# A change to a kernel

A Trainium2 kernel in raw Bass. Each change is traced through the code before it is run; then its result is given, and at the end why.

## The inputs

From the reference program:

~~~python
kernel_name = 'mk_seq_preln_d1_jaxref_r4_f01435'
_drawn_inputs = setup_inputs
def setup_inputs(seed: int=0):
    np.random.seed(seed)
    _w = jnp.asarray
    def _L0_attn_setup():
        import jax, jax.numpy as jnp
        import numpy as np
        BLOCK_H = 32
        BLOCK_W = 32
        N_FEAT = 1024
        K_FEAT = 1024
        key = jax.random.key(seed)
        k1, k2, k3 = jax.random.split(key, 3)
        data = jax.random.normal(k1, (4, 256, K_FEAT), dtype=jnp.float32)
        weight = jax.random.normal(k2, (N_FEAT, K_FEAT), dtype=jnp.float32) * 0.02
        nb, kb = (N_FEAT // BLOCK_H, K_FEAT // BLOCK_W)
        block_pattern = jax.random.randint(k3, (nb, kb), 0, 2, dtype=jnp.int32)
        mask = jnp.repeat(jnp.repeat(block_pattern, BLOCK_H, axis=0), BLOCK_W, axis=1)
        return {'data': data, 'weight': weight, 'mask': mask}
    _L0_attn_in = _L0_attn_setup()
    def _L0_ffn_setup():
        import jax, jax.numpy as jnp
        import numpy as np
        TOP_K = 2
        key = jax.random.key(seed)
        k0, k1, k2 = jax.random.split(key, 3)
        B, S, D, H, E = (4, 512, 1024, 1024, 8)
        sc = 1.0 / np.sqrt(D).astype(np.float32)
        x = jax.random.normal(k0, (B, S, D), dtype=jnp.float32)
        W_gate = jax.random.normal(k1, (D, E), dtype=jnp.float32) * sc
        b_gate = jnp.zeros((E,), dtype=jnp.float32)
        W_e = jax.random.normal(k2, (E, D, H), dtype=jnp.float32) * sc
        b_e = jnp.zeros((E, H), dtype=jnp.float32)
        return {'x': x, 'W_gate': W_gate, 'b_gate': b_gate, 'W_e': W_e, 'b_e': b_e}
    _L0_ffn_in = _L0_ffn_setup()
    _d = {'L0_attn_data': _L0_attn_in['data'], 'L0_attn_weight': _L0_attn_in['weight'], 'L0_attn_mask': _L0_attn_in['mask'], 'L0_ffn_W_gate': _L0_ffn_in['W_gate'], 'L0_ffn_b_gate': _L0_ffn_in['b_gate'], 'L0_ffn_W_e': _L0_ffn_in['W_e'], 'L0_ffn_b_e': _L0_ffn_in['b_e']}
    _x0 = _d['L0_attn_data']
    _d['L0_attn_data'] = jax.random.normal(jax.random.fold_in(jax.random.key(seed), 1), (4, 512, 1024), dtype=_x0.dtype)
    del _x0
    return _d
def setup_inputs(seed=0):
    import zlib
    import numpy as np
    out = dict(_drawn_inputs(seed))
    spreads = {'L0_ffn_b_gate': (0.0, 0.1), 'L0_ffn_b_e': (0.0, 0.1)}
    factors = {}
    for name, (base, spread) in spreads.items():
        noise = np.random.default_rng([zlib.crc32(name.encode()), seed]).standard_normal(out[name].shape)
        drawn = base * np.exp(spread * noise) if base else spread * noise
        out[name] = jnp.asarray(drawn.astype(out[name].dtype))
    for name, factor in factors.items():
        out[name] = (out[name] * factor).astype(out[name].dtype)
    return out
~~~

## The kernel

This version passes the check below. Parts that the changes do not touch are left out, as marked.

~~~python
from contextlib import ExitStack
import concourse.bass as bass
from concourse import mybir
F32 = mybir.dt.float32
F32R = mybir.dt.float32r
F16 = mybir.dt.float16
BF16 = mybir.dt.bfloat16
I32 = mybir.dt.int32
U16 = mybir.dt.uint16
ALU = mybir.AluOpType
ACT = mybir.ActivationFunctionType
AX = mybir.AxisListType
P = 128
# ... lines 14 to 17 left out
def build(nc, data, weight, w_gate, b_gate, w_e, b_e, data_t, weight_t, mask_blocks, out):
    N_TOK, D = data.shape
    N_EXP, _, H = w_e.shape
    KT = D // P
    NB = N_TOK // P
    HALF = 512
    NH = H // HALF
    NT = D // P
    SUB = 32
    NSUB = D // SUB
    JB = N_TOK // P
# ... lines 29 to 35 stand in the diff
    N_LATE = N_BLOCKS - EARLY
    LAST = N_BLOCKS - 1
    assert (SNAP + 1) * P * TOP_K >= EARLY * P * N_EXP and SNAP < NB - 3
    assert D == 1024 and H == D and weight.shape == (D, D) and NC == P and N_EXP == 8
    HD = D // 2
    N_QUART = 4
    QUARTER = D // N_QUART
    ctx = ExitStack()
    with ctx:
        x2_rows = nc.dram_tensor("x2_rows", (N_TOK, D), F32, kind="Internal").ap()
        x2_planes = nc.dram_tensor("x2_planes", (N_TOK, 2 * D), U16, kind="Internal").ap()
        cursor = [(nc.sbuf_base + 63) // 64 * 64]
        def at(name, shape, dt, offset):
            return nc.alloc_sbuf_tensor_at(name, shape, dt, offset=offset)
        def sb(name, shape, dt):
            size = 1
            for s in shape[1:]:
                size *= s
            size *= 2 if dt == F16 else 4
            t = at(name, shape, dt, cursor[0])
            cursor[0] += (size + 31) // 32 * 32
            return t
        slot_base = cursor[0]
        slots = sb("slots", [P, 2, 2, KT, H], F32R)
        slot_bytes = 2 * KT * H * 4
        w_stage = at("w_stage", [P, NT, D], F32, slot_base)
        mask_stage = at("mask_stage", [P, NT, D], I32, slot_base + NT * D * 4)
        row_stage = at("row_stage", [P, NT, D], F32, slot_base + NT * D * 4)
        w0_stage = at("w0_stage", [P, KT, H], F32, slot_base + slot_bytes // 2)
        wT = at("wT", [P, 2, KT, D], F32R, slot_base + slot_bytes)
        raw_offset = cursor[0]
        raw = sb("raw", [P, 2, H], F32)
        bias_offset = cursor[0]
        planes = [at("planes_even", [P, 2, D], U16, raw_offset), at("planes_odd", [P, 2, D], U16, bias_offset + H * 4)]
        bias_slot = sb("bias_slot", [P, 2, H], F32)
        xb = sb("xb", [P, 2, D], F32)
        xr_offset = cursor[0]
        xr = sb("xr", [P, 2, D], F32)
        xT = sb("xT", [P, 2, 2, KT, P], F32R)
        x2 = sb("x2", [P, 2, D], F32)
# ... lines 76 to 78 left out
        tri = sb("tri", [P, P], F16)
        ones16 = sb("ones16", [P, P], F16)
        lane = sb("lane", [P, P], F16)
        own = sb("own", [P, N_EXP], F32)
        first_col = sb("first_col", [P, 1], F32)
        tri_e = sb("tri_e", [P, N_EXP, N_EXP], F32)
        upto = sb("upto", [P, N_EXP], F32)
        eminus = sb("eminus", [P, 2], F32)
        spare = sb("spare", [P, 1], F32)
        half_neg = sb("half_neg", [P, 1], F32)
# ... lines 89 to 102 stand in the diff
        foldedT = sb("foldedT", [P, QUARTER], F32)
        blocks_k = sb("blocks_k", [P, KT, NSUB], BF16)
        blocks_n = sb("blocks_n", [P, KT, P // SUB], F16)
        share4 = sb("share4", [P, FIRST, N_EXP], F32)
        logit4 = sb("logit4", [P, FIRST, N_EXP], F32)
        rank4 = sb("rank4", [P, FIRST, N_EXP], F32)
        chosen4 = sb("chosen4", [P, FIRST, N_EXP], F16)
        chosen_tok4 = sb("chosen_tok4", [P, FIRST, N_EXP], F32)
        pos_i4 = sb("pos_i4", [P, FIRST, N_EXP], I32)
        pos_r4 = sb("pos_r4", [P, FIRST, N_EXP], I32)
        pos_j4 = sb("pos_j4", [P, FIRST, N_EXP], I32)
        assert cursor[0] <= rows_b_offset + D * 4
        cursor[0] = end
# ... lines 116 to 125 left out
        low_bits = sb("low_bits", [P, N_EXP], I32)
        high_bits = sb("high_bits", [P, N_EXP], I32)
        bg = sb("bg", [P, N_EXP], F32)
        st = sb("st", [P, 2, 6], F32)
        mv = sb("mv", [P, 2, 2], F32)
        rs = sb("rs", [P, 2], F32)
        share = sb("share", [P, N_EXP], F32)
        logit = sb("logit", [P, N_EXP], F32)
        gt = sb("gt", [P, N_EXP, N_EXP], F32)
        eq = sb("eq", [P, N_EXP, N_EXP], F32)
        rank = sb("rank", [P, N_EXP], F32)
        chosen = sb("chosen", [P, N_EXP], F16)
        chosen_tok = sb("chosen_tok", [P, 2, N_EXP], F32)
        count = sb("count", [P, N_EXP], F32)
# ... lines 140 to 146 stand in the diff
        rows_a_offset = cursor[0]
        rows_a = sb("rows_a", [P, D], F32)
        eq4 = at("eq4", [P, FIRST, N_EXP, N_EXP], F32, rows_a_offset)
        gt4 = at("gt4", [P, FIRST, N_EXP, N_EXP], F32, rows_a_offset + FIRST * N_EXP * N_EXP * 4)
        count_max = sb("count_max", [P, 1], F32)
        is_max = sb("is_max", [P, N_EXP], F32)
        best = sb("best", [P, 1], F32)
        first = sb("first", [P, N_EXP], F32)
        first_no = sb("first_no", [P, 1], F32)
        others = sb("others", [P, N_EXP], F32)
        expert_at = sb("expert_at", [P, N_EXP], I32)
# ... lines 158 to 160 left out
        order_row = sb("order_row", [P, N_EXP, JB], F16)
        order_col = sb("order_col", [P, 1], F32)
        ahead = sb("ahead", [P, P], F16)
# ... lines 164 to 168 left out
        tok_early = sb("tok_early", [P, EARLY], I32)
        end, cursor[0] = cursor[0], xr_offset
# ... lines 171 to 173 left out
        act_c16 = sb("act_c16", [P, 2], F16)
        queueT = sb("queueT", [P, P], F32)
        pick = sb("pick", [P, N_LATE], F32)
        meta_in = sb("meta_in", [P, N_LATE + N_EXP], F16)
        empty = sb("empty", [P, N_LATE], F32)
        tok_of = sb("tok_of", [P, N_LATE], I32)
        e_of = sb("e_of", [P, N_LATE], I32)
        slot_of = sb("slot_of", [P, N_LATE], I32)
        ready_of = sb("ready_of", [P, N_LATE], I32)
        through = sb("through", [P, N_EXP], I32)
        pace = sb("pace", [P, KT // 2, N_EXP - 1], I32)
        turn_part = sb("turn_part", [P, KT // 2, N_EXP - 1], I32)
        turn_no = sb("turn_no", [P, KT // 2, N_EXP - 1], I32)
        tail_no = sb("tail_no", [P, KT // 2, N_EXP - 1], I32)
# ... lines 188 to 194 stand in the diff
            if t < FIRST:
                return w_stage[:, 2 + t, cols]
            return (xr[:, 0, cols], x2T[:].rearrange("p k t -> p (k t)")[:, cols], xr[:, 1, cols])[t % 3]
        def uses_of(ring, t):
            return len([u for u in range(FIRST, t) if u % 3 == ring])
        def raw_t(t):
            place = {2: 0, 3: 1, 4: 6, 5: 7}.get(t)
            return xb[:, t % 2, :] if place is None else w_stage[:, place, :]
        spread = row_hot[:].rearrange("p e r -> p (e r)").rearrange("p (r q) -> p r q", q=P)
        sum_row = raw[:, 1, :]
# ... lines 205 to 232 left out
        def sem(name):
            return ctx.enter_context(nc.semaphore(name))
        def even_odd(name):
            return [sem(name + "_even"), sem(name + "_odd")]
        s_first, s_const, s_vconst = sem("s_first"), sem("s_const"), sem("s_vconst")
        s_wg, s_bg = sem("s_wg"), sem("s_bg")
        s_spare = sem("s_spare")
        s_w = [sem(f"s_w{r}") for r in range(NT)]
        s_m = [sem(f"s_m{r}") for r in range(NT)]
        l_x, l_raw, l_bias = (even_odd(n) for n in ("l_x", "l_raw", "l_bias"))
        l_x0 = [sem(f"l_x0_{t}") for t in range(FIRST + 2)]
        l_xr0 = [sem(f"l_xr0_{t}") for t in range(FIRST)]
        l_x1f = sem("l_x1f")
        s_r = [sem(f"s_r{r}") for r in range(NT)]
        l_xr, l_x1 = ([sem(f"{n}_{i}") for i in range(3)] for n in ("l_xr", "l_x1"))
        l_w0 = [sem(f"l_w0_{kt}") for kt in range(KT)]
        l_x2, l_add = (even_odd(n) for n in ("l_x2", "l_add"))
        l_gather = [sem(f"l_gather{i}") for i in range(3)]
        l_planes_in = even_odd("l_planes_in")
        c_sum, c_blocks, c_blocks_n, c_wlo = sem("c_sum"), sem("c_blocks"), sem("c_blocks_n"), sem("c_wlo")
        c_spread, c_spread_n, c_repeat = sem("c_spread"), sem("c_spread_n"), sem("c_repeat")
        c_masked, c_whi, c_rows = sem("c_masked"), sem("c_whi"), sem("c_rows")
        c_diag, c_sums, c_srow = sem("c_diag"), sem("c_sums"), sem("c_srow")
        c_cor, c_sown, c_shift = sem("c_cor"), sem("c_sown"), sem("c_shift")
        c_top4, c_place = sem("c_top4"), sem("c_place")
        c_mean1, c_sq1, c_t1, c_xhi, c_xlo = sem("c_mean1"), sem("c_sq1"), sem("c_t1"), sem("c_xhi"), sem("c_xlo")
        c_mm, c_res, c_st2, c_ln2 = sem("c_mm"), sem("c_res"), sem("c_st2"), sem("c_ln2")
        c_rs1, c_rs2 = sem("c_rs1"), sem("c_rs2")
        c_prep, c_part, c_fold, c_gw = sem("c_prep"), sem("c_part"), sem("c_fold"), sem("c_gw")
        c_fold_out, c_unfold = sem("c_fold_out"), sem("c_unfold")
        c_gate, c_gated, c_logit = sem("c_gate"), sem("c_gated"), sem("c_logit")
        c_top, c_pos, c_hot, c_ids, c_queue = sem("c_top"), sem("c_pos"), sem("c_hot"), sem("c_ids"), sem("c_queue")
        c_tab_d, c_tab_p = sem("c_tab_d"), sem("c_tab_p")
        c_hi0, c_lo0, c_split = sem("c_hi0"), sem("c_lo0"), sem("c_split")
        c_turn, c_rhi, c_rlo, c_half = sem("c_turn"), sem("c_rhi"), sem("c_rlo"), sem("c_half")
        c_out, c_seed, c_bits = sem("c_out"), sem("c_seed"), sem("c_bits")
        c_first, c_pick = sem("c_first"), sem("c_pick")
        c_pace = sem("c_pace")
        c_planes, c_clear, l_turn = sem("c_planes"), sem("c_clear"), sem("l_turn")
        l_planes = even_odd("l_planes")
        c_tok_half = sem("c_tok_half")
        ST, TOP, PLACE, HOT, RS1, RS2, GATES = 3, 11, 4, 3, 2, 4, 5
        FIRST_KNOWN, FIRST_TOK = 4, 15
        HI0_AT = {10: (0,), 11: (1, 2), 12: (3,), 13: (4, 5), 14: (6,), 15: (7,)}
        GATHER_AT = NB - 2
        def by_dma(b):
            return b > EARLY + 2 and (b % 2 == 1 or b >= TAIL)
        def turns_of_pe(b):
            return len([c for c in range(1, b + 1) if not by_dma(c)])
# ... lines 282 to 291 stand in the diff
            return 3 if b % 2 == 1 else SPARE_RING
        def plane_rows_of(b):
            return len([c for c in range(1, b + 1) if by_dma(c) and c % 2 == b % 2])
# ... lines 295 to 302 stand in the diff
            return t - FIRST + 1
        def x_side(t):
            return psT[:, 0, :, :] if t == NB else raw_t(t).rearrange("p (k t) -> p k t", t=P)
        block = ctx.enter_context(nc.Block())
        NFIRST, NIDENT = 8, 5
        NCONST = 14
        NVCONST = 7
        WARM = (32, 24)
        PAIR = NT // NH
        @block.sync
        def _(eng):
            def load_x(t):
                if t in (2, 3, 4, 5):
                    eng.wait_ge(c_wlo, {2: 1, 3: 2, 4: 7, 5: 8}[t])
                elif t in (6, 7):
                    eng.wait_ge(c_xlo, t - 5)
                    eng.wait_ge(c_gate, t - 5)
                elif t >= 8:
                    eng.wait_ge(c_xlo, t - 1)
                    eng.wait_ge(c_gate, t - 1)
                landed = l_x0[t] if t < FIRST + 2 else l_x[t % 2]
                eng.dma_start(raw_t(t), data_t[t]).then_inc(landed, 16)
            def load_rows(t):
                if t < FIRST:
                    eng.wait_ge(c_wlo, 3 + t)
                elif t >= FIRST + 3:
                    eng.wait_ge(l_x1[t % 3], 16 * uses_of(t % 3, t))
                    eng.wait_ge(c_ln2, t - 2)
                landed = l_xr0[t] if t < FIRST else l_xr[t % 3]
                eng.dma_start(resid(t), data[t * P:(t + 1) * P, :]).then_inc(landed, 16)
# ... lines 333 to 348 left out
            def store_planes(t):
                eng.wait_ge(c_planes, t + 1)
# ... lines 351 to 386 left out
            def expert_of(place):
                return eng.value_load(expert_at[0:1, place:place + 1], min_val=0, max_val=N_EXP - 1)
# ... lines 389 to 410 left out
                eng.wait_ge(l_planes[p], 16 * (NB // 2))
            eng.wait_ge(c_sown, NH * (NB - FIRST))
            eng.wait_ge(c_sums, NH)
            eng.wait_ge(c_cor, NH * FIRST)
            for place in range(1, N_EXP):
                expert = expert_of(place)
                for kt in range(KT):
                    n = KT * (place - 1) + kt
                    if n >= 2:
                        eng.wait_ge(c_split, 2 * KT + 2 * (n - 1))
                    if kt % 2 == 0 and n > KT:
# ... lines 422 to 433 stand in the diff
                a, b = PASSES[i]
                for kt in range(KT):
                    last = eng.matmul(psum, xT[:, p, a, kt, :], moving(b, kt), start=(i == 0 and kt == 0 and not seeded),
                                      stop=(i == len(PASSES) - 1 and kt == KT - 1), skip_group_check=seeded)
                return last
            def products(psum, p, moving, seeded=False):
                for i in range(len(PASSES)):
                    last = one_pass(i, psum, p, moving, seeded)
                return last
            def w_half(n):
# ... lines 444 to 491 left out
            def enqueue(t):
# ... lines 493 to 495 left out
                for e in range(N_EXP):
                    last = eng.matmul(psQ[:, e * JB:(e + 1) * JB], row_hot[:, e, :], blk_tok[:, e, :],
                                      start=(t == 0 and e == 0), stop=(t == NB - 1), skip_group_check=True)
                last.then_inc(c_ids, 1)
# ... lines 500 to 511 left out
            def row_of_sums(n):
                eng.wait_ge(c_diag, PAIR * (n + 1))
                eng.wait_ge(c_res, NH + n + 1)
                eng.matmul(psT[:, 0, PAIR * n:PAIR * (n + 1), :].rearrange("p r n -> p (r n)"), ones[:],
                           diagonals[:, PAIR * n:PAIR * (n + 1), :].rearrange("p r n -> p (r n)"),
                           start=True, stop=True).then_inc(c_sums, 1)
            def gate(t):
# ... lines 519 to 522 left out
                for kt in range(KT):
                    q = kt % N_QUART
                    last = eng.matmul(psG[32 * q:32 * q + 32, 0:P], gates[:, kt, :], raw_t(t)[:, kt * P:(kt + 1) * P],
                                      start=(kt < N_QUART), stop=(kt >= KT - N_QUART))
                last.then_inc(c_gate, 1)
            def logits(t):
# ... lines 529 to 533 left out
                elif t > FIRST:
                    eng.wait_ge(c_top, TOP * (t - FIRST - 1) + 2)
                eng.matmul(psL4[:, t, :] if t < FIRST else psL, gated[:], fold, start=True, stop=True).then_inc(c_logit, 1)
# ... lines 537 to 635 left out
            last.then_inc(c_unfold, 1)
# ... lines 637 to 639 left out
            eng.matmul(psV, ones[:], fold_part[:], start=True, stop=True).then_inc(c_unfold, 1)
# ... lines 641 to 691 left out
            def transpose_rows(b):
                eng.wait_ge(l_gather[turns_of_pe(b) % 3], 16 * (turns_of_pe(b) // 3 + 1))
                if b == 0:
                    eng.wait_ge(c_sq1, NB)
                elif b == 1:
                    eng.wait_ge(c_xlo, NB + 1)
                elif b == 2:
                    eng.wait_ge(c_queue, 1)
                else:
                    eng.wait_ge(c_rhi, 2 * (b - 2))
                for kt in range(KT):
                    last = eng.transpose(psT[:, turn_bank(b), kt, :], rows_of(b, slice(kt * P, (kt + 1) * P)), ident[:])
                last.then_inc(c_t1 if b == 0 else c_turn, 1)
            eng.sem_inc(c_half, NH)
# ... lines 706 to 741 left out
            eng.wait_ge(c_rhi, 1)
# ... lines 743 to 754 left out
            for b in range(EARLY, N_BLOCKS):
                if b > EARLY and b + 1 < N_BLOCKS and not by_dma(b + 1):
                    transpose_rows(b + 1)
                s = eng.value_load(slot_of[0:1, b - EARLY:b - EARLY + 1], min_val=0, max_val=1)
                ready = eng.value_load(ready_of[0:1, b - EARLY:b - EARLY + 1], min_val=2 * KT, max_val=2 * KT * N_EXP)
                eng.wait_ge(c_rhi, 2 * b if by_dma(b) else 2 * b - 1)
                eng.wait_ge(c_split, ready)
                for n in range(NH):
                    cols = slice(n * HALF, (n + 1) * HALF)
# ... lines 764 to 773 left out
        def _(eng):
            def x_hi(t):
                if t == NB:
                    eng.wait_ge(c_t1, 1)
                elif t < FIRST + 2:
# ... lines 779 to 783 left out
                eng.activation(xT[:, t % 2, HI, :, :], x_side(t), ACT.Copy).then_inc(c_xhi, 1)
            def block_sums(c):
# ... lines 786 to 788 left out
                eng.activation(rows_a[:], mask_stage[:, c, :], ACT.Copy, accum_out=block_sum[:, c:c + 1]).then_inc(c_sum, 1)
# ... lines 790 to 792 left out
                eng.activation(blocks_k[:, c, :], diagonal[:], ACT.Copy, scale=block_sum[:, c:c + 1]).then_inc(c_blocks, 1)
            def w_hi(c):
                eng.wait_ge(c_masked, c + 1)
                eng.activation(wT[:, HI, c, :], w_stage[:, c, :], ACT.Copy).then_inc(c_whi, 1)
            def mean1(t):
# ... lines 798 to 807 left out
                eng.activation(junk(t), resid(t), ACT.Copy, scale=-1.0 / D, accum_out=minus_mean1[:, t:t + 1]).then_inc(c_mean1, 1)
# ... lines 809 to 817 left out
            def sum_diagonal(r):
                eng.wait_ge(c_rows, r + 1)
                eng.activation(diagonals[:, r, :], ident[:], ACT.Copy, scale=row_sum[:, r:r + 1]).then_inc(c_diag, 1)
            def copy_sums():
                eng.wait_ge(c_sums, NH)
                eng.activation(sum_row, psT[:, 0, :, :].rearrange("p k t -> p (k t)"), ACT.Copy).then_inc(c_srow, 1)
            def fold_out():
                eng.wait_ge(c_fold, 1)
                eng.activation(foldedT[:], psF, ACT.Copy).then_inc(c_fold_out, 1)
            def seed_mean(t, n):
# ... lines 828 to 831 left out
                eng.activation(psO[:, n, :], sum_row[:, n * HALF:(n + 1) * HALF], ACT.Copy,
                               scale=minus_mean1[:, t:t + 1]).then_inc(c_sown, 1)
            def gate_out(t):
                eng.wait_ge(c_gate, t + 1)
                if t > 0:
                    eng.wait_ge(c_logit, t)
                eng.activation(gated[:], psG[:, 0:P], ACT.Copy).then_inc(c_gated, 1)
            def split_planes(t):
# ... lines 840 to 842 left out
                elif t == 1:
                    eng.wait_ge(c_sums, NH)
                else:
                    eng.wait_ge(l_planes[t % 2], 16 * (t // 2))
                eng.activation(planes[t % 2][:], x2[:, t % 2, :].bitcast(U16).rearrange("p (d h) -> p h d", h=2), ACT.Copy).then_inc(c_planes, 1)
            def norm2(t):
                if t >= 2:
                    eng.wait_ge(l_x2[t % 2], 16 * (t // 2))
                    eng.wait_ge(c_planes, t - 1)
# ... lines 852 to 855 left out
            eng.activation(spread.rearrange("p r (g s) -> p (r g) s", s=SUB),
                           diagonal[:].unsqueeze(2).to_broadcast([P, NSUB, SUB]), ACT.Copy).then_inc(c_repeat, 1)
# ... lines 858 to 941 left out
            def seed_half(b, slot, n):
                cols = slice(n * HALF, (n + 1) * HALF)
# ... lines 944 to 951 left out
                eng.activation(psO[:, n, :], bias, ACT.Copy).then_inc(c_seed, 1)
            for i in range(LOOP, NB + 1):
# ... lines 954 to 966 left out
                if i < NB:
                    for kt in HI0_AT.get(i, ()):
                        eng.wait_ge(l_w0[kt], 16)
                        if kt == 0:
                            eng.wait_ge(l_x1f, 16 * FIRST)
                            eng.wait_ge(c_gate, FIRST + 2)
                            eng.wait_ge(c_xlo, FIRST + 2)
                            eng.wait_ge(c_ln2, FIRST)
                        eng.activation(slots[:, 0, HI, kt, :], w0_stage[:, kt, :], ACT.Copy).then_inc(c_hi0, 1)
                    gate_out(i)
                if i + 1 < NB:
                    stats1(i + 1)
                    seed_mean(i + 1, 0)
                if i < NB:
# ... lines 981 to 997 stand in the diff
            def rows_hi(b):
                eng.wait_ge(c_turn, turns_of_pe(b))
                if b >= 2:
                    eng.wait_ge(c_half, NH * b)
                else:
                    eng.wait_ge(c_mm, NH * NB)
                eng.activation(xT[:, b % 2, HI, :, :], psT[:, turn_bank(b), :, :], ACT.Copy).then_inc(c_rhi, 1)
                if b == 1:
                    eng.wait_ge(l_x1[1], 16 * uses_of(1, NB))
                else:
                    eng.wait_ge(c_rlo, b - 1)
                eng.activation(x2T[:], psT[:, turn_bank(b), :, :], ACT.Copy).then_inc(c_rhi, 1)
            def biases_of(b):
                if b < EARLY:
                    return None
                if b == EARLY:
                    eng.wait_ge(c_tab_d, 15)
                slot = eng.value_load(slot_of[0:1, b - EARLY:b - EARLY + 1], min_val=0, max_val=1)
                ready = eng.value_load(ready_of[0:1, b - EARLY:b - EARLY + 1], min_val=2 * KT, max_val=2 * KT * N_EXP)
                eng.wait_ge(c_split, ready)
                return slot
            eng.sem_inc(l_turn, 16)
            rows_hi(1)
            for b in range(N_BLOCKS):
                if 1 < b + 1 < N_BLOCKS and b != 1 and not by_dma(b + 1):
                    rows_hi(b + 1)
                if b + 1 < N_BLOCKS and by_dma(b + 1):
                    join_rows(b + 1)
                if b >= 2:
                    eng.wait_ge(l_add[b % 2], 16 * (b // 2))
                for n in range(NH):
                    eng.wait_ge(c_half, NH * (b + 1) + n + 1)
                    eng.activation(xb[:, b % 2, n * HALF:(n + 1) * HALF], psO[:, n, :], ACT.Relu,
                                   scale=1.0 / TOP_K).then_inc(c_out, 1)
                    if b + 1 < N_BLOCKS:
# ... lines 1033 to 1041 stand in the diff
        def _(eng):
            eng.wait_ge(s_first, NIDENT)
            eng.tensor_reduce(diagonal[:], ident[:].rearrange("p (q x) -> p x q", q=N_QUART), AX.X, ALU.add).then_inc(c_prep, 1)
            eng.memset(count[:], 0.0).then_inc(s_vconst, 1)
            eng.memset(two[:], float(TOP_K)).then_inc(s_vconst, 1)
            eng.memset(psF, 0.0).then_inc(s_vconst, 1)
            eng.memset(gates[:, :, 2 * N_EXP:], 0.0).then_inc(c_gw, 1)
            eng.wait_ge(s_const, NCONST - 1)
            eng.tensor_reduce(eminus[:, 0:1], upto[:], AX.X, ALU.add).then_inc(s_vconst, 1)
            eng.wait_ge(s_vconst, 4)
            eng.tensor_scalar(eminus[:, 1:2], eminus[:, 0:1], -1.0, 1.0, ALU.mult, ALU.add).then_inc(s_vconst, 1)
            eng.tensor_scalar(first_col[:], eminus[:, 0:1], float(P * JB), float(-P * JB * N_EXP), ALU.mult, ALU.add).then_inc(s_vconst, 1)
            eng.wait_ge(s_vconst, 6)
            eng.scalar_tensor_tensor(first_col[:], spare[:], float(P), first_col[:], ALU.mult, ALU.add).then_inc(s_vconst, 1)
            def stats2_half(t, n):
# ... lines 1057 to 1062 left out
                eng.bn_stats(st[:, n, :], resid(t, slice(n * HD, (n + 1) * HD))).then_inc(c_st2, 1)
# ... lines 1064 to 1072 left out
            def residual(t, n):
                cols = slice(n * HALF, (n + 1) * HALF)
# ... lines 1075 to 1079 left out
            def correct(t, n):
                cols = slice(n * HALF, (n + 1) * HALF)
# ... lines 1082 to 1087 left out
            def top2(t):
                g = group_of(t)
                base = TOP * (g - 1)
                eng.wait_ge(c_logit, t + 1)
# ... lines 1092 to 1120 left out
            def hots(t, pos_r, pos_j, toks):
                if t > 0:
                    eng.wait_ge(c_hot, HOT * t)
                    eng.wait_ge(c_ids, t)
                eng.tensor_tensor(blk_hot[:], lane[:, 0:JB].unsqueeze(1).to_broadcast([P, N_EXP, JB]),
                                  pos_j.unsqueeze(2).to_broadcast([P, N_EXP, JB]), ALU.is_equal).then_inc(c_hot, 1)
                eng.tensor_tensor(row_hot[:], lane[:].unsqueeze(1).to_broadcast([P, N_EXP, P]),
# ... lines 1128 to 1130 left out
            def take_places(t):
# ... lines 1132 to 1141 left out
                eng.tensor_tensor(pos_j[:], pos_i[:], high_bits[:], ALU.logical_shift_right).then_inc(c_place, 1)
# ... lines 1143 to 1148 left out
            def top2_first():
# ... lines 1150 to 1154 left out
                eng.wait_ge(c_logit, FIRST)
# ... lines 1156 to 1184 left out
            def places_first():
# ... lines 1186 to 1192 left out
                eng.tensor_tensor(pos_j4[:], pos_i4[:], high_bits[:].unsqueeze(1).to_broadcast(group4), ALU.logical_shift_right).then_inc(c_place, 1)
# ... lines 1194 to 1197 left out
            def read_queue():
                eng.wait_ge(c_ids, NB)
                eng.tensor_copy(queue[:], psQ).then_inc(c_queue, 1)
            def pick_first():
# ... lines 1202 to 1207 left out
                eng.scalar_tensor_tensor(first[:], lanes, float(-N_EXP), is_max[:], ALU.add, ALU.mult).then_inc(c_pick, 1)
# ... lines 1209 to 1211 left out
                eng.tensor_scalar(first_no[:], best[:], float(N_EXP), None, ALU.add).then_inc(c_first, 1)
# ... lines 1213 to 1219 left out
                eng.tensor_scalar(moved[:], first[:], first_no[:, 0:1], float(-JB), ALU.mult, ALU.mult).then_inc(c_first, 1)
                eng.wait_ge(c_first, 5)
                eng.scalar_tensor_tensor(moved[:, 0:1], first_no[:], float(JB), moved[:, 0:1], ALU.mult, ALU.add).then_inc(c_first, 1)
# ... lines 1223 to 1233 left out
                eng.tensor_scalar(late[:], order_col[:], float(EARLY), None, ALU.is_ge).then_inc(c_first, 1)
                eng.tensor_scalar(upto_place[:], lanes, float(N_EXP - 1), place[:, 0:1], ALU.subtract, ALU.is_ge).then_inc(c_first, 1)
            def early_tokens():
                eng.wait_ge(c_ids, SNAP + 1)
# ... lines 1238 to 1242 left out
                eng.tensor_scalar(tok_early[:], first_tok[:], -1.0, float(N_TOK), ALU.mult, ALU.add).then_inc(c_first, 1)
# ... lines 1244 to 1263 left out
            def gate_columns():
                eng.wait_ge(s_wg, 16)
                eng.tensor_reduce(wg_part[:], wg[:].rearrange("p k e -> p e k"), AX.X, ALU.add).then_inc(c_part, 1)
                eng.tensor_copy(gates[:, :, 0:N_EXP], wg[:]).then_inc(c_gw, 1)
            def fold_parts():
                eng.wait_ge(c_unfold, 1)
                folded = psU.rearrange("p (c q x) -> p q c x", q=N_QUART, x=32)[:, :, :, 0:N_EXP]
                eng.tensor_copy(gates[:, :, N_EXP:2 * N_EXP].rearrange("p (q c) e -> p q c e", q=N_QUART), folded).then_inc(c_gw, 1)
                eng.wait_ge(c_gw, 3)
                eng.tensor_reduce(fold_part[:], gates[:, :, N_EXP:2 * N_EXP].rearrange("p k e -> p e k"), AX.X, ALU.add).then_inc(c_part, 1)
            def fold_centre():
                eng.wait_ge(c_unfold, 2)
                eng.tensor_copy(wg_sum[:], psW).then_inc(c_gw, 1)
                eng.wait_ge(c_part, 2)
                eng.scalar_tensor_tensor(gates[:, :, N_EXP:2 * N_EXP], psV.unsqueeze(1).to_broadcast([P, KT, N_EXP]), -1.0 / D,
                                         gates[:, :, N_EXP:2 * N_EXP], ALU.mult, ALU.add).then_inc(c_gw, 1)
# ... lines 1280 to 1427 left out
            eng.scalar_tensor_tensor(tok_of[:], empty[:], float(N_TOK), psG[:, 64:64 + N_LATE], ALU.add, ALU.subtract).then_inc(c_tab_d, 1)
            eng.wait_ge(c_tab_p, 4)
            eng.tensor_scalar(e_of[:], psM[:, 0:N_LATE], float(N_EXP - 1), None, ALU.add).then_inc(c_tab_d, 1)
            eng.tensor_scalar(through[:], psM[:, N_LATE:], float(NH), float(NH * (1 + EARLY)), ALU.mult, ALU.add).then_inc(c_tab_d, 1)
            eng.wait_ge(c_tab_d, 12)
            eng.tensor_scalar(slot_of[:], e_of[:], 1, None, ALU.bitwise_and).then_inc(c_tab_d, 1)
            eng.tensor_scalar(ready_of[:], e_of[:], 1.0, float(2 * KT), ALU.add, ALU.mult).then_inc(c_tab_d, 1)
            for n in range(NH):
                eng.tensor_scalar(tok_half[:, n:n + 1], tok_col(LAST), float(NH), float(n), ALU.mult, ALU.add).then_inc(c_tok_half, 1)
            eng.wait_ge(c_mm, NH * NB)
            for kt in range(KT):
                if kt == KT - 1:
                    eng.wait_ge(l_bias[1], 16)
                split_chunk(1, kt)
            eng.wait_ge(c_tab_d, 15)
            for j in range(KT // 2):
                eng.scalar_tensor_tensor(pace[:, j, :], through[:, 0:N_EXP - 1], float(j), through[:, 1:N_EXP],
                                         ALU.add, ALU.min).then_inc(c_pace, 1)
            eng.wait_ge(c_pace, KT // 2)
            for j in range(KT // 2):
                eng.scalar_tensor_tensor(turn_no[:, j, :], through[:, 1:N_EXP], -2.0, pace[:, j, :],
# ... lines 1449 to 1455 stand in the diff
            eng.wait_ge(c_pace, KT + 4)
            eng.scalar_tensor_tensor(turn_part[:], turn_no[:], float(N_TURNS), tail_no[:], ALU.min, ALU.add).then_inc(c_pace, 1)
            eng.wait_ge(c_pace, KT + 5)
            eng.tensor_scalar(turn_no[:], turn_part[:], float(turns_of_dma(LAST)), 1.0, ALU.min, ALU.add).then_inc(c_pace, 1)
            eng.wait_ge(c_pace, KT + 6)
            eng.tensor_scalar(after_turn[:], turn_no[:], 16.0, None, ALU.mult).then_inc(c_pace, 1)
            for e in range(2, N_EXP):
                for kt in range(KT):
                    if kt % 2 == 0:
                        when = pace[0:1, kt // 2, e - 2:e - 1]
                        used = eng.value_load(when, min_val=NH, max_val=NH * (N_BLOCKS + 1))
                        eng.wait_ge(c_half, used)
                    if kt == KT - 1:
                        eng.wait_ge(l_bias[e % 2], 16 * (e // 2 + 1))
                    split_chunk(e, kt)
        @block.gpsimd
        def _(eng):
            eng.memset(ident[:], 0.0).then_inc(s_first, 1)
            eng.memset(group[:], 1.0).then_inc(s_first, 1)
# ... lines 1475 to 1509 left out
            def inverse_std1(t):
# ... lines 1511 to 1513 left out
                eng.tensor_scalar(rs[:, 0:1], squares1[:, t:t + 1], 1.0 / D, EPS, ALU.mult, ALU.add).then_inc(c_rs1, 1)
# ... lines 1515 to 1526 left out
                eng.tensor_scalar(drop, mean, -1.0, None, ALU.mult).then_inc(c_rs2, 1)
                eng.wait_ge(c_rs2, RS2 * t + 1)
                eng.tensor_tensor(inverse, rs[:, 1:2], half_neg[:], ALU.pow).then_inc(c_rs2, 1)
                eng.wait_ge(c_rs2, RS2 * t + 3)
                eng.tensor_scalar(shift, mean, inverse, -1.0, ALU.mult, ALU.mult).then_inc(c_rs2, 1)
            def gather_rows(b):
                if by_dma(b):
                    if turns_of_dma(b) == 1:
                        eng.wait_ge(c_clear, 1)
                        for p in range(2):
                            eng.wait_ge(l_planes[p], 16 * (NB // 2))
                    elif b == TAIL:
                        eng.wait_ge(c_clear, 2)
                    else:
                        eng.wait_ge(l_turn, 16 * (turns_of_dma(b - 2) + 1))
                    eng.indirect_dma_start(rows_of(b).bitcast(U16), None, x2_planes,
                                           bass.IndirectOffsetOnAxis(ap=tok_col(b), axis=0),
                                           bounds_check=N_TOK - 1, oob_is_err=False).then_inc(l_planes_in[b % 2], 16)
                    return
                if b == 3:
                    eng.wait_ge(c_t1, 1)
                elif b > 3:
                    eng.wait_ge(c_turn, turns_of_pe(b) - 3)
                known = (SNAP + 1) * P if b < EARLY else N_TOK
                eng.indirect_dma_start(rows_of(b), None, x2_rows[0:known, :],
                                       bass.IndirectOffsetOnAxis(ap=tok_col(b), axis=0),
                                       bounds_check=known - 1, oob_is_err=False).then_inc(l_gather[turns_of_pe(b) % 3], 16)
            for t in range(FIRST):
                inverse_std1(t)
# ... lines 1556 to 1580 left out
            def rows_lo(b):
                eng.wait_ge(c_rhi, 2 * b)
                eng.tensor_tensor(xT[:, b % 2, LO, :, :], x2T[:], xT[:, b % 2, HI, :, :].bitcast(F32), ALU.subtract).then_inc(c_rlo, 1)
            def add_rows(b):
                if b > 0:
                    eng.wait_ge(l_add[(b - 1) % 2], 16 * ((b - 1) // 2 + 1))
                eng.wait_ge(c_out, NH * (b + 1))
                eng.indirect_dma_start(out, bass.IndirectOffsetOnAxis(ap=tok_col(b), axis=0),
                                       xb[:, b % 2, :], None, bounds_check=N_TOK - 1, oob_is_err=False,
                                       compute_op=ALU.add).then_inc(l_add[b % 2], 16)
            halves_out = out.rearrange("t (n h) -> (t n) h", n=NH)
            def add_last_rows():
                b = LAST
                eng.wait_ge(l_add[(b - 1) % 2], 16 * ((b - 1) // 2 + 1))
                eng.wait_ge(c_tok_half, NH)
                for n in range(NH):
                    eng.wait_ge(c_out, NH * b + n + 1)
                    eng.indirect_dma_start(halves_out, bass.IndirectOffsetOnAxis(ap=tok_half[:, n:n + 1], axis=0),
                                           xb[:, b % 2, n * HALF:(n + 1) * HALF], None, bounds_check=NH * N_TOK - 1, oob_is_err=False,
                                           compute_op=ALU.add).then_inc(l_add[b % 2], 16)
# ... lines 1601 to 1603 left out
                eng.wait_ge(l_x1[p], 16 * uses_of(p, NB))
            for p in range(2):
                eng.wait_ge(l_x2[p], 16 * (NB // 2))
            eng.wait_ge(s_spare, 16)
            eng.wait_ge(c_tab_d, 11)
            gather_rows(2)
            gather_rows(3)
            eng.wait_ge(c_planes, NB)
            eng.memset(x2[:, 1, :], 0.0).then_inc(c_clear, 1)
            add_rows(0)
# ... lines 1614 to 1633 stand in the diff
    import concourse.bacc as bacc
    from concourse.bass_utils import run_bass_kernel_spmd
    nc = bacc.Bacc("TRN2", target_bir_lowering=False, num_devices=1)
    B, S, D = inputs["L0_attn_data"].shape
    arrays, args = {}, []
    for name in _INS:
        a = np.ascontiguousarray(inputs[name])
        if name == "L0_attn_data":
            a = a.reshape(B * S, D)
        if name == "L0_ffn_W_gate":
            a = np.ascontiguousarray(a.reshape(D // P, P, -1).transpose(1, 0, 2)).reshape(P, -1)
        arrays[name] = a
        args.append(nc.dram_tensor(name, a.shape, mybir.dt.from_np(a.dtype), kind="ExternalInput").ap())
    blocks = arrays["L0_attn_data"].reshape(-1, P, D // P, P)
    arrays["data_t"] = np.ascontiguousarray(blocks.transpose(0, 3, 2, 1)).reshape(-1, P, D)
    arrays["weight_t"] = np.ascontiguousarray(arrays["L0_attn_weight"].T)
    squares = np.asarray(inputs["L0_attn_mask"]).reshape(D // 32, 32, D // 32, 32)
    arrays["mask_blocks"] = np.ascontiguousarray(squares.transpose(2, 0, 1, 3)).reshape(D, D)
    for name in ("data_t", "weight_t", "mask_blocks"):
        args.append(nc.dram_tensor(name, arrays[name].shape, mybir.dt.from_np(arrays[name].dtype), kind="ExternalInput").ap())
    args.append(nc.dram_tensor("rows_out", (B * S + P, D), F32, kind="ExternalOutput").ap())
    build(nc, *args)
    r = run_bass_kernel_spmd(nc, [arrays], core_ids=[0])
    return r.results[0]["rows_out"][:B * S].reshape(B, S, D)
~~~

## The check

Each version is built for the chip and then run in the instruction-level simulator with its race detector on. The run must end, and the outputs must be finite and agree with the reference within bounds. A version can fail by a data race, a semaphore race, a deadlock, NaN or inf, wrong values, a read of memory that it has not written, or a refusal by the build. The simulator fills memory that was never written with NaN and refuses most reads of bytes that still belong to an earlier tile. The race detector takes semaphore waits and drains, with what follows from them, as order. Queue order serves between TensorE's matmuls and transposes, except in the row-tile case below; on another engine it does not order a compute instruction's write after an earlier compute instruction's read, whatever the distance. It also counts as data races, when nothing orders them, two engines on one PSUM bank and 32-partition quadrant, reads included; two matmuls from different row tiles of one tiling mode into one bank and quadrant; and two Pool instructions in which different Q7 cores both read or both write the same 16 partitions, the cores being counted from each operand's start partition. A wait on an engine's compute instruction covers its earlier compute instructions. Most reads of SBUF or PSUM bytes last written under another tensor's name are refused, padding included.

## Change 1, to the kernel above

~~~diff
--- before.py
+++ after.py
@@ -29,7 +29,7 @@
     NC = N_EXP * JB
     N_BLOCKS = (TOP_K * N_TOK + N_EXP * (P - 1)) // P
     EARLY = 2
-    TAIL = 24
+    TAIL = 6
     SNAP = 7
     FIRST = 4
     LOOP = 8
@@ -89,14 +89,17 @@
         wg = sb("wg", [P, KT, N_EXP], F32)
         wg_part = sb("wg_part", [P, N_EXP], F32)
         wg_sum = sb("wg_sum", [P, N_EXP], F32)
-        gates = sb("gates", [P, KT, 32], F32)
         diagonal = sb("diagonal", [P, NSUB], F32)
         fold = diagonal[:, 0:2 * N_EXP]
         off_group = sb("off_group", [P, P // SUB], F32)
         block_sum = sb("block_sum", [P, KT], F32)
         row_sum = sb("row_sum", [P, NT], F32)
+        routing_offset = cursor[0]
+        row_hot = sb("row_hot", [P, N_EXP, P], F16)
+        gates = sb("gates", [P, KT, 32], F32)
         gated = sb("gated", [P, P], F32)
         ones = sb("ones", [P, P], F32)
+        assert cursor[0] == routing_offset + D * 4
         rows_b_offset = cursor[0]
         rows_b = sb("rows_b", [P, D], F32)
         end, cursor[0] = cursor[0], rows_b_offset
@@ -140,7 +143,6 @@
         pos_i = sb("pos_i", [P, N_EXP], I32)
         pos_r = sb("pos_r", [P, N_EXP], I32)
         pos_j = sb("pos_j", [P, N_EXP], I32)
-        row_hot = sb("row_hot", [P, N_EXP, P], F16)
         blk_hot = sb("blk_hot", [P, N_EXP, JB], F16)
         blk_tok = sb("blk_tok", [P, N_EXP, JB], F16)
         queue = sb("queue", [P, NC], F32)
@@ -188,7 +190,7 @@
         after_turn = sb("after_turn", [P, KT // 2, N_EXP - 1], I32)
         tok_half = sb("tok_half", [P, NH], I32)
         assert cursor[0] <= xr_offset + D * 4 and end <= nc.sbuf_usable_end
-        turned = at("turned", [P, 2 * KT, P], U16, xr_offset + D * 4)
+        turned = [at("turned_even", [P, 2 * KT, P], U16, routing_offset), at("turned_odd", [P, 2 * KT, P], U16, xr_offset + D * 4)]
         def rows_of(b, cols=slice(0, D)):
             return (rows_a[:, cols], rows_b[:, cols], x2[:, 0, cols], x2[:, 1, cols])[ring_of(b)]
         def resid(t, cols=slice(0, D)):
@@ -282,10 +284,13 @@
         def turns_of_dma(b):
             return len([c for c in range(1, b + 1) if by_dma(c)])
         def gather_lead(b):
-            return 4 if by_dma(b) and not by_dma(b - 1) else 3
-        def turn_lead(b):
-            return 2 if by_dma(b - 1) else 3
-        SPARE_RING = turns_of_pe(TAIL - 6) % 3
+            return 4 if by_dma(b) else 3
+        SPARE_TURN = turns_of_pe(TAIL - 2) - 2
+        SPARE_RING = SPARE_TURN % 3
+        def turned_by(b):
+            return turned[turns_of_dma(b) % 2][:]
+        def block_turned(k):
+            return [b for b in range(N_BLOCKS) if by_dma(b)][k - 1]
         def ring_of(b):
             if not by_dma(b):
                 return turns_of_pe(b) % 3
@@ -295,8 +300,6 @@
         N_TURNS = turns_of_dma(TAIL - 1)
         assert TAIL % 2 == 0 and not by_dma(TAIL - 2)
         assert [b for b in range(TAIL) if by_dma(b)] == list(range(5, 5 + 2 * N_TURNS, 2))
-        def added_by_end(p):
-            return (N_BLOCKS - 1 - p) // 2 + 1 + (NH - 1 if p == LAST % 2 else 0)
         def turn_bank(b):
             return 0 if b == 0 else (b + 1) % 2
         def group_of(t):
@@ -422,12 +425,15 @@
                         pair = n // 2 - 1
                         if n == KT + 2:
                             eng.wait_ge(c_pace, KT + 7)
-                        turned_by = after_turn[0:1, pair % (KT // 2), pair // (KT // 2) - 1:pair // (KT // 2)]
-                        eng.wait_ge(l_turn, eng.value_load(turned_by, min_val=16, max_val=16 * (turns_of_dma(LAST) + 1)))
+                        landed_by = after_turn[0:1, pair % (KT // 2), pair // (KT // 2) - 1:pair // (KT // 2)]
+                        eng.wait_ge(l_turn, eng.value_load(landed_by, min_val=16, max_val=16 * (turns_of_dma(LAST) + 1)))
                     eng.dma_start(raw[:, kt % 2, :], w_rows(expert, kt)).then_inc(l_raw[kt % 2], 16)
                 load_bias(place, expert)
             for p in range(2):
-                eng.wait_ge(l_add[p], 16 * added_by_end(p))
+                added = (N_BLOCKS - 1 - p) // 2 + 1
+                if p == LAST % 2:
+                    added += NH - 1
+                eng.wait_ge(l_add[p], 16 * added)
         @block.tensor
         def _(eng):
             def one_pass(i, psum, p, moving, seeded=False):
@@ -981,17 +987,24 @@
                     split_planes(i - 1)
             def turn_rows(b):
                 eng.wait_ge(l_planes_in[b % 2], 16 * plane_rows_of(b))
-                if turns_of_dma(b) == 1:
+                k = turns_of_dma(b)
+                if k == 1:
                     eng.wait_ge(l_x1[2], 16 * uses_of(2, NB))
                     eng.wait_ge(c_ln2, NB)
+                elif k == 2:
+                    eng.wait_ge(c_ids, NB)
+                    eng.wait_ge(c_gate, NB)
+                    eng.wait_ge(c_logit, NB)
+                    eng.wait_ge(c_sums, NH)
+                    eng.wait_ge(c_unfold, 2)
                 else:
-                    eng.wait_ge(c_rhi, 2 * (b + 1 - turn_lead(b)))
-                eng.dma_start_transpose(turned[:], rows_of(b).bitcast(U16)).then_inc(l_turn, 16)
+                    eng.wait_ge(c_rhi, 2 * block_turned(k - 2))
+                eng.dma_start_transpose(turned_by(b), rows_of(b).bitcast(U16)).then_inc(l_turn, 16)
             def join_rows(b):
                 eng.wait_ge(l_turn, 16 * (turns_of_dma(b) + 1))
                 eng.wait_ge(c_rlo, b - 1)
                 eng.activation(x2T[:].bitcast(U16).rearrange("p k (t h) -> p h (k t)", h=2),
-                               turned[:].rearrange("p (h k) t -> p h (k t)", h=2), ACT.Copy).then_inc(c_rhi, 1)
+                               turned_by(b).rearrange("p (h k) t -> p h (k t)", h=2), ACT.Copy).then_inc(c_rhi, 1)
                 eng.wait_ge(c_rhi, 2 * b - 1)
                 eng.wait_ge(c_half, NH * b)
                 eng.activation(xT[:, b % 2, HI, :, :], x2T[:], ACT.Copy).then_inc(c_rhi, 1)
@@ -1033,9 +1046,8 @@
                         if n == 0:
                             slot = biases_of(b + 1)
                         seed_half(b + 1, slot, n)
-                    for c in (b + 2, b + 3):
-                        if n == 0 and c < N_BLOCKS and by_dma(c) and c - b == turn_lead(c):
-                            turn_rows(c)
+                    if n == 0 and b + 3 < N_BLOCKS and by_dma(b + 3):
+                        turn_rows(b + 3)
                     if b == 1 and n == 0:
                         rows_hi(b + 1)
         @block.vector
@@ -1449,7 +1461,7 @@
                                          ALU.add, ALU.min).then_inc(c_pace, 1)
             eng.wait_ge(c_pace, KT)
             eng.tensor_scalar(turn_part[:], turn_no[:], -3.0, None, ALU.add).then_inc(c_pace, 1)
-            eng.tensor_scalar(after_turn[:], turn_no[:], float(3 - 2 * TAIL), 0.0, ALU.add, ALU.max).then_inc(c_pace, 1)
+            eng.tensor_scalar(after_turn[:], turn_no[:], float(5 - 2 * TAIL), 0.0, ALU.add, ALU.max).then_inc(c_pace, 1)
             eng.wait_ge(c_pace, KT + 2)
             eng.tensor_scalar(turn_no[:], turn_part[:], 2, None, ALU.logical_shift_right).then_inc(c_pace, 1)
             eng.tensor_scalar(tail_no[:], after_turn[:], 1, None, ALU.logical_shift_right).then_inc(c_pace, 1)
@@ -1614,20 +1626,18 @@
             for b in range(1, N_BLOCKS):
                 if b + 1 < N_BLOCKS and not by_dma(b + 1):
                     rows_lo(b + 1)
+                if b == TAIL - 5:
+                    eng.wait_ge(c_turn, SPARE_TURN)
+                    eng.memset(rows_of(TAIL), 0.0).then_inc(c_clear, 1)
                 for c in (b + 3, b + 4):
                     if c < N_BLOCKS and c - b == gather_lead(c):
                         gather_rows(c)
-                if b == TAIL - 4:
-                    eng.wait_ge(c_turn, turns_of_pe(TAIL - 6))
-                    eng.memset(rows_of(TAIL), 0.0).then_inc(c_clear, 1)
                 if b + 1 < N_BLOCKS and by_dma(b + 1):
                     rows_lo(b + 1)
                 if b < LAST:
                     add_rows(b)
                 else:
                     add_last_rows()
-            for p in range(2):
-                eng.wait_ge(l_add[p], 16 * added_by_end(p))
 _INS = ["L0_attn_data", "L0_attn_weight", "L0_ffn_W_gate", "L0_ffn_b_gate", "L0_ffn_W_e", "L0_ffn_b_e"]
 def kernel(**inputs):
     import numpy as np
~~~

### Trace

1. Hunks in order.
 - `TAIL` 24 to 6, which alters `by_dma`.
 - `row_hot` moves next to `gates`, `gated` and `ones` at `routing_offset`, under an assert.
 - `turned` becomes two tiles, `turned_even` over the routing bytes and `turned_odd` over `xr[:, 1]`.
 - `gather_lead` becomes 4 for every DMA block and `turn_lead` goes. `SPARE_TURN`, `turned_by` and `block_turned` arrive.
 - `added_by_end` is inlined on sync, where `turned_by` is renamed `landed_by`.
 - `turn_rows` and `join_rows` use two buffers, with new waits for k = 2 and k >= 3.
 - ACT issues `turn_rows(b + 3)` only.
 - The `after_turn` constant goes from 3 to 5 minus 2*TAIL.
 - The Pool clear moves to `b == TAIL - 5`, before the gathers, and the last Pool `l_add` waits go.

2. Sizes. N_TOK = 2048, NB = 16, N_BLOCKS = (4096 + 1016)//128 = 39, LAST = 38. `by_dma` now holds for 5, 6, ..., 38, which is 34 turns; PE turns are blocks 0 to 4. `N_TURNS` = turns_of_dma(5) = 1, and the assert compares [5] with range(5, 7, 2) = [5]. `not by_dma(4)` holds. The builder's asserts close.

3. Space. `row_hot` is 8*128*2 = 2048 bytes, `gates` 8*32*4 = 1024, `gated` 512, `ones` 512: 4096 = D*4, so the new assert holds. `turned_even` is 16*128*2 = 4096, an exact fit. No tile is added to the total. `spread` is built after `row_hot` exists. Closed.

4. Rings. `SPARE_TURN` = turns_of_pe(4) - 2 = 2 and `SPARE_RING` = 2, so even DMA blocks use `x2[:, 0]` and odd ones `x2[:, 1]`. Block 2 also uses ring 2. Is it still being read when cleared? At Pool trip b = 1, `eng.wait_ge(c_turn, SPARE_TURN)` waits for 2. `transpose_rows(0)` counts on `c_t1`, so 2 means blocks 1 and 2 have been transposed. The memset of `x2[:, 0]` is safe. The first clear gives `c_clear` 1 and this one 2; `gather_rows(6)` waits for 2, and `gather_rows(5)` for 1, which the earlier Pool instruction provides. Closed.

5. Gathers on Pool: b = 1 issues 4 and 5, b = 2 issues 6, b = 3 issues 7, and so on. Turns on ACT: b = 2 issues 5, b = 3 issues 6, b = 4 issues 7, the last at b = 35 for block 38. Does anything wait for a later thing? `turn_rows(7)` has k = 3 and waits `c_rhi` 2*5 = 10, which `join_rows(5)` at the top of ACT trip 4 supplies. `turn_rows(8)` waits 12, from `join_rows(6)` at trip 5. Gather 7 waits for turn 5, issued at ACT trip 2; the gather is Pool trip 3. Gather 38 waits `l_turn` 16*(turns_of_dma(36)+1) = 528, from a turn issued at ACT trip 33. No cycle appears.

6. Pace. The old tail had block 24 turned at trip 22, with (x + 3 - 48) >> 1 reaching 1 at x = 47 = 2*22 + 3. The new tail turns block 6 at trip 3, and (x + 5 - 12) >> 1 reaches 1 at x = 9 = 2*3 + 3. The constant follows the new lead. Sync's bound is 16*(34 + 1) = 560, the final value of `l_turn`. Closed as a count.

7. Routing bytes. Odd k takes `turned[1]`, even k `turned[0]`. The first user of `turned_even` is block 6 (k = 2), which waits `c_ids` 16 (matmuls reading `row_hot`), `c_gate` 16 (`gates`), `c_logit` 16 (`gated`), `c_sums` 2 and `c_unfold` 2 (`ones`). Other reads of `ones` may lie in lines left out; that is not guessed at. Every printed reader is covered. For `turned_odd`, block 5 keeps the `l_x1[2]` and `c_ln2` waits on `xr`. For later k, `c_rhi` 2*block_turned(k - 2) means the join of the same buffer's former contents has read it. The buffers close.

8. How many transposes share `l_turn` at once? All do `.then_inc(l_turn, 16)`. In the earlier version there was one buffer, and each turn waited on the `c_rhi` of the preceding turn's join, which had itself waited on `l_turn`: one transpose in flight. Now a turn waits on the join two turns back. Take blocks 5 and 6. ACT trip 2 issues `turn_rows(5)`; trip 3 issues `turn_rows(6)`. In between, `join_rows(4)` is not run, since block 4 is a PE block, and `join_rows(5)` comes only at the top of trip 4. Does another wait order them?
 - `turn_rows(6)` waits on `l_planes_in[0]` 16, from gather 6.
 - Gather 6 takes the `b == TAIL` branch and waits only on `c_clear` 2.
 - `c_ids`, `c_gate`, `c_logit`, `c_sums` and `c_unfold` belong to the first phase.
 None depends on turn 5 having landed, so transposes 5 and 6 can be in flight together.

9. The waits then. `l_turn` starts at 16 from `eng.sem_inc(l_turn, 16)`. `join_rows(5)` does `eng.wait_ge(l_turn, 16 * (turns_of_dma(b) + 1))`, which is 32. That is met by turn 5's sixteen increments, or by turn 6's, or by a mixture. Both turns have been issued before that wait. Gather 7 on Pool waits for the same 32 before overwriting `x2[:, 1]`, turn 5's source.

10. Does the shared ACT queue rescue it? The Trainium skill's DMA page states that completion is not FIFO per issuing engine, and that two in-flight DMAs on one semaphore can let a wait for the first pass on the second's increments; it asks for one semaphore per in-flight slot. So queue order does not close the question.

11. A middle trip. At ACT trip 10, `join_rows(11)` waits for turn 11, then `turn_rows(13)` is issued while turn 12, issued at trip 9, may still be moving. Turn 13's gather waited for turn 11 only, and `c_rhi` 22 is block 11's join. `join_rows(12)` at trip 11 waits for `l_turn` 16*9 = 144 with 12 and 13 both able to supply it. The pattern repeats to the end. Sync's `landed_by` waits read the same mixed count.

12. Is the rest of the file consistent with such sharing? `l_planes_in` is split even and odd; `l_gather` has three semaphores. Those in-flight transfers have their own counters, but `l_turn` stayed single when its depth went from one to two.

13. Removed Pool end waits: sync still waits `l_add[p]` for 20 + 1 on even p (20 adds plus the extra half, LAST being even) and 19 on odd. The output's completion stays covered.

14. Weighing. Asserts, sizes, buffer reuse, trip order and pace constants close. The open fault is `l_turn`: two transposes unordered with each other increment one semaphore, and `join_rows(5)` waits for 32, a value that either can bring. It exists by structure, whatever the timing; a data race on `turned_odd` or `x2[:, 1]` would only follow from it. The forecast is a semaphore race, with the reservation that the detector might take transposes of one queue as completing in order.

Verdict before the run: it fails with a semaphore race (chance of passing: 23 in 100).

### Result

The version failed with a semaphore race.

~~~text
SemaphoreRace: Activation (I-13039) increments semaphore 230:l_turn from 32 to 48 and is not ordered after Pool (I-16513)'s wait for it >= 32, which can be met by Activation (I-12987) (incremented it to 32) and also by this update: on hardware the wait may pass after either.
~~~

## Trying a fix

Steps 8 and 9 found it: likely `turn_rows(5)` is I-12987, `turn_rows(6)` I-13039, and `gather_rows(7)` holds Pool I-16513's wait for 32. A repair must order each turn after its predecessor's landing; waiting in `turn_rows` also mends `join_rows` and sync's `landed_by`, and keeps both buffers.

~~~diff
--- before.py
+++ after.py
@@ -989,4 +989,5 @@
                 eng.wait_ge(l_planes_in[b % 2], 16 * plane_rows_of(b))
                 k = turns_of_dma(b)
+                eng.wait_ge(l_turn, 16 * k)
                 if k == 1:
                     eng.wait_ge(l_x1[2], 16 * uses_of(2, NB))
~~~

Turn k now starts only after `l_turn` holds 16*k, the seeded 16 plus all k - 1 earlier turns, so each later increment follows those any wait counted. Turn 6 waits for 32, turn 38 for 544. Each awaited transpose was issued a trip earlier on ACT, so no cycle arises. No byte or semaphore is added. The remaining risk is a data race on the routing bytes, since other readers of `ones` may stand in left-out lines. Chance of passing: 83 in 100.

The patched version passed the check.

The run confirms that chaining the turns removes the race; it was not run on a chip. The patch orders `l_turn` for `join_rows`, the gathers and sync, but more than needed: two transposes can no longer be in flight, though both buffers stay. "a repair must order each turn after its predecessor's landing" is false: a separate semaphore per buffer, with the waits recounted, would also do. The feared race on `ones` did not appear.

## Why change 1 failed

An increment that a `>=` wait did not count is safe if it is ordered after the wait, or after the increments that the wait counted; with neither order it races if the wait can also be met by it in place of a counted one. Turn 6's increments had neither order against gather 7's wait for 32. One semaphore per in-flight slot, which the Trainium skill's DMA page asks for, is one cure; an added order is another. Before the change, `eng.wait_ge(c_rhi, 2 * (b + 1 - turn_lead(b)))` waited for the preceding join, which had waited on `l_turn`.

A chip is exposed too: mixed increments could let gather 7 overwrite `x2[:, 1]` during turn 5.

The trace in hindsight. Steps 8 and 9 decided it, and they hold.

The result settles step 14's doubt: the detector does not take transposes issued from one queue as completing in order. Step 7 set aside readers of `ones` in left-out lines; the patched version passes with the same routing-byte waits in `turn_rows`, so that doubt closes for the simulator on the patched version.

To carry over. When a change lets more than one DMA that increments the same semaphore be in flight, check for each wait that every increment it did not count is ordered after the wait or after the increments that the wait counted, or that every in-flight slot has its own semaphore. Issuing the transfers from one queue does not supply that order.
